# A change to a kernel

A Trainium2 kernel in raw Bass. Each change is traced through the code before it is run; then its result is given, and at the end why.

## The inputs

From the reference program:

~~~python
kernel_name = 'mk_seq_preln_d1_jaxref_r4_9157f5'
~~~

The reference program's inputs, by name, type and shape:

~~~text
L0_attn_hidden_states: float32 [2, 1024, 512]
L0_attn_residual: float32 [2, 512, 512]
L0_attn_W_in: float32 [512, 2368]
L0_attn_conv_w: float32 [1280, 4]
L0_attn_conv_b: float32 [1280]
L0_attn_A_log: float32 [64]
L0_attn_D: float32 [64]
L0_attn_dt_bias: float32 [64]
L0_attn_norm_w: float32 [1024]
L0_attn_W_out: float32 [1024, 512]
L0_attn_mup_vector: float32 [2368]
L0_ffn_gate_w: float32 [1408, 512]
L0_ffn_up_w: float32 [1408, 512]
L0_ffn_down_w: float32 [512, 1408]
L0_ffn_gate_s: float32 [1408]
L0_ffn_up_s: float32 [1408]
L0_ffn_down_s: float32 [512]
~~~

## The kernel

This version passes the check below. Parts that the changes do not touch are left out, as marked.

~~~python
import concourse.bass as bass
from concourse import mybir
from contextlib import ExitStack
import numpy as np
F32 = mybir.dt.float32
F32R = mybir.dt.float32r
I32 = mybir.dt.int32
I16 = mybir.dt.int16
ACT = mybir.ActivationFunctionType
ALU = mybir.AluOpType
P = 128
BATCH, LEN, HID = 2, 1024, 512
# ... lines 13 to 16 left out
BLOCKS = LEN // P
# ... lines 18 to 24 left out
STEPS = P // Q
GROUPS = 4
GH = HEADS // GROUPS
RING = GROUPS
# ... lines 29 to 89 left out
def mixer_phase(nc, x, w_in, w_out, packed, cum_dram, whole_dram, x1_dram, mlp_packed, down_s, hand):
    with ExitStack() as ctx:
# ... lines 92 to 129 left out
        ps_tok, ps_out = pb("ps_tok"), pb("ps_out")
# ... lines 131 to 152 left out
        step_decayed, tokd_turned, tokd_kept = sem("step_decayed"), sem("tokd_turned"), sem("tokd_kept")
        tok_turned, tok_kept, cb_made, x_turned = sem("tok_turned"), sem("tok_kept"), sem("cb_made"), sem("x_turned")
        xpad_made, xw_made, carry_made, carry_scaled, carry_added = (
            sem("xpad_made"), sem("xw_made"), sem("carry_made"), sem("carry_scaled"), sem("carry_added"))
        diffed, clamped, faded, mixed, ring_free = sem("diffed"), sem("clamped"), sem("faded"), sem("mixed"), sem("ring_free")
# ... lines 158 to 161 left out
        ss_made, gvar_made, gvar_eps, rs_made, out_made, x1_made = (
            sem("ss_made"), sem("gvar_made"), sem("gvar_eps"), sem("rs_made"), sem("out_made"), sem("x1_made"))
# ... lines 164 to 205 left out
        def _(sp):
            sp.dma_start(xin[:], x_by_block[0]).then_inc(x_in, 16)
            sp.dma_start(consts[:], packed).then_inc(consts_in, 16)
            for n in range(PIECES):
# ... lines 210 to 214 left out
                elif n < EVENTS:
# ... lines 216 to 228 left out
            def load_whole(i, first):
                sp.wait_ge(whole_out, 16 * i + 16)
                if not first:
# ... lines 232 to 234 left out
            def load_cums(i, j, g, opening=False):
                if not opening:
                    sp.wait_ge(ring_free, GROUPS * (STEPS * i + j - 1) + g + 1)
# ... lines 238 to 241 left out
            def load_res(i, j, first):
                if first:
# ... lines 244 to 256 left out
            def body(i, first, last):
                if not first:
                    store_x1(i - 1, 0)
                load_res(i, 0, first)
                for g in range(GROUPS):
                    load_cums(i, 1, g)
                if not first:
                    store_x1(i - 1, 1)
                load_res(i, 1, first)
                if i + 2 < BLOCKS:
                    load_x(i + 2)
                if not last:
# ... lines 269 to 271 left out
                    for g in range(GROUPS):
# ... lines 273 to 279 left out
            for g in range(GROUPS):
# ... lines 281 to 283 left out
            for i in range(1, BLOCKS - 1):
                body(i, False, False)
            body(BLOCKS - 1, False, True)
            sp.wait_ge(projected, EVENTS * BLOCKS)
# ... lines 288 to 299 left out
        def _(pool):
# ... lines 301 to 335 left out
            def diff(i, j, g):
                c = STEPS * i + j
                pool.wait_ge(ring_in[g], 32 * (c + 1))
                pool.wait_ge(tokd_kept, c + 1)
# ... lines 340 to 355 left out
            def rms_scale(c, j):
                pool.wait_ge(gvar_made, c + 1)
# ... lines 358 to 360 left out
            def body(i, first, last):
                for j in range(STEPS):
                    c = STEPS * i + j
                    opening, closing = first and j == 0, last and j == 1
                    if j == 0 and not last:
# ... lines 366 to 373 left out
                    if not closing:
                        for g in range(GROUPS):
                            diff(i + j, 1 - j, g)
            pool.wait_ge(filled, 4)
            for g in range(GROUPS):
                diff(0, 0, g)
            body(0, True, False)
            for i in range(1, BLOCKS - 1):
                body(i, False, False)
            body(BLOCKS - 1, False, True)
# ... lines 384 to 388 left out
            fold_squares(STEPS * BLOCKS - 1)
            rms_scale(STEPS * BLOCKS - 1, 1)
        @block.scalar
        def _(act):
# ... lines 393 to 407 left out
            def evacuate(j, e):
                act.wait_ge(projected, EVENTS * j + e + 1)
                if e == 0:
                    act.wait_ge(dt_made, j)
                    for made, part, f in ((dt_abs, dt_e, ACT.Abs), (evacuated, dt_v, ACT.Relu)):
                        for b in range(BATCH):
                            r = slice(b * HEADS, (b + 1) * HEADS)
                            last = act.activation(part[r, :], ps_proj[0][r, b * P:(b + 1) * P], f,
                                                  bias=consts[r, C_DTB:C_DTB + 1], scale=consts[r, C_MUP + PT - 1:C_MUP + PT])
                        last.then_inc(made, 1)
                    act.wait_ge(dt_abs, j + 1)
                    act.activation(dt_e[:], dt_e[:], ACT.Exp, scale=-1.0).then_inc(dt_exp, 1)
                    act.wait_ge(dt_exp, j + 1)
                    act.wait_ge(cum_made, j)
                    act.activation(dt_p[:], dt_e[:], ACT.Copy, scale=log_c[-1]).then_inc(soft_step, 1)
                    return
                if e == 1:
                    act.wait_ge(halo_kept, j)
                if e == 6:
                    act.wait_ge(gate_made, STEPS * j)
                for h, m in enumerate(event_tiles(e)):
                    src = ps_proj[e % 2][:, h * TOK:(h + 1) * TOK].rearrange("p (b t) -> p b t", b=BATCH)
                    if m < ZT:
                        made = act.activation(sz[:, m, :, :], src, ACT.Silu, scale=col(C_MUP + m))
                    else:
                        steps = cin[:, m - ZT, :, TAPS - 1:].rearrange("p (j b) t -> p b j t", b=BATCH)
                        made = act.activation(steps, src.rearrange("p b (j t) -> p b j t", j=STEPS), ACT.Copy, scale=col(C_MUP + m))
                made.then_inc(evacuated, 1)
# ... lines 436 to 461 left out
                for m in tiles:
                    act.wait_ge(tap_made, N_TAPS * j + tap_at(m, TAPS - 1) + 1)
                    act.activation(cx[:, m, :, :], cx[:, m, :, :], ACT.Silu).then_inc(conv_made, 1)
            def keep_halo(j):
                act.wait_ge(tap_made, N_TAPS * (j + 1))
                act.activation(cin[:, :, 0:BATCH, 0:TAPS - 1], cin[:, :, BATCH:, Q:], ACT.Copy).then_inc(halo_kept, 1)
            def keep_tok(c):
                act.wait_ge(tok_turned, c + 1)
                act.activation(tok[:], ps_tok[:, 0:P], ACT.Copy).then_inc(tok_kept, 1)
            def keep_tokd(i, j):
                c = STEPS * i + j
                act.wait_ge(tokd_turned, c + 1)
                act.activation(tokd[:, j, :, :].rearrange("p n h -> p (n h)"), ps_tokd, ACT.Copy).then_inc(tokd_kept, 1)
            def clamp(c, g):
                act.wait_ge(diffed, GROUPS * c + g + 1)
                act.activation(ring[:, g, :, :], ring[:, g, :, :], ACT.Relu).then_inc(clamped, 1)
            def fade(c, g):
                act.wait_ge(clamped, GROUPS * c + g + 1)
                act.activation(ring[:, g, :, :], ring[:, g, :, :], ACT.Exp, scale=-1.0).then_inc(faded, 1)
            def make_skip(i, j):
                act.wait_ge(conv_made, CT * (i + 1))
                act.wait_ge(y_made, STEPS * i + j)
                for m in range(ZT):
                    made = act.activation(skip[:, m, :], cx_step(m, j), ACT.Copy, scale=col(C_D + m))
                made.then_inc(skip_made, 1)
            def gate_hi(c):
                act.wait_ge(gate_made, c + 1)
                act.wait_ge(out_made, c)
                act.activation(g_hi[:].rearrange("p m (b t) -> p m b t", b=BATCH), ps_y_by_tile, ACT.Copy).then_inc(g_hi_made, 1)
            def square(c):
                act.wait_ge(g_split, c + 1)
                act.wait_ge(ss_made, c)
                act.activation(sq[:].rearrange("p m (b t) -> p m b t", b=BATCH), ps_y_by_tile, ACT.Square).then_inc(squared, 1)
            def mean_square(c, j):
                act.wait_ge(ss_made, c + 1)
                act.wait_ge(rs_made, c)
                act.activation(gvar[:, j:j + 1], ps_ss, ACT.Copy, scale=1.0 / D_SSM).then_inc(gvar_made, 1)
            def store_x1(i, j):
                act.wait_ge(x1_made, STEPS * i + j + 1)
                for b in range(BATCH):
                    act.dma_start(x1_by_step[STEPS * i + j, b, :, :], xres[half(b), j, :]).then_inc(x1_out[j], 16)
            def body(i, first, last):
                c = STEPS * i
                keep_tok(c)
                clamp(c, 0)
                if not first:
                    square(c - 1)
                clamp(c, 1)
                fade(c, 0)
                clamp(c, 2)
                fade(c, 1)
                clamp(c, 3)
                fade(c, 2)
                fade(c, 3)
                if not first:
                    evacuate(i, 6)
                    evacuate(i, 7)
                else:
                    for n in range(EARLY, PIECES):
                        weight_hi(n)
                    act.wait_ge(lo_made, PIECES)
                make_skip(i, 0)
                evacuate(i, 8)
                keep_tokd(i, 1)
                evacuate(i, 9)
                if not last:
                    norm_hi(i + 1, 0)
                    norm_hi(i + 1, 1)
                if not first:
                    mean_square(c - 1, 1)
                gate_hi(c)
                if not last:
                    evacuate(i + 1, 0)
                c = STEPS * i + 1
                keep_tok(c)
                clamp(c, 0)
                square(c - 1)
                clamp(c, 1)
                fade(c, 0)
                if not last:
# ... lines 542 to 557 stand in the diff
                    first_taps(i + 1, CONV_ORDER[6:8])
                    conv_silu(i + 1, CONV_ORDER[0:4])
                    evacuate(i + 1, 5)
                    first_taps(i + 1, CONV_ORDER[8:10])
                    conv_silu(i + 1, CONV_ORDER[4:8])
                mean_square(c - 1, 0)
                if not last:
                    conv_silu(i + 1, CONV_ORDER[8:10])
                    keep_halo(i + 1)
                    keep_tokd(i + 1, 0)
                gate_hi(c)
            weight_hi(0)
            weight_hi(1)
            norm_hi(0, 0)
            norm_hi(0, 1)
            for n in range(2, 6):
                weight_hi(n)
            act.wait_ge(zeroed, 7)
            evacuate(0, 0)
            evacuate(0, 1)
            first_taps(0, CONV_ORDER[0:2])
            weight_hi(6)
            evacuate(0, 2)
            first_taps(0, CONV_ORDER[2:4])
            weight_hi(7)
            make_run(0)
            evacuate(0, 3)
            first_taps(0, CONV_ORDER[4:6])
            weight_hi(8)
            evacuate(0, 4)
            first_taps(0, CONV_ORDER[6:8])
            conv_silu(0, CONV_ORDER[0:2])
            weight_hi(9)
            evacuate(0, 5)
            first_taps(0, CONV_ORDER[8:10])
            conv_silu(0, CONV_ORDER[2:4])
            weight_hi(10)
            act.wait_ge(lo_made, LANDED_Z)
            evacuate(0, 6)
            conv_silu(0, CONV_ORDER[4:6])
            evacuate(0, 7)
            conv_silu(0, CONV_ORDER[6:10])
            keep_halo(0)
            keep_tokd(0, 0)
            body(0, True, False)
            for i in range(1, BLOCKS - 1):
                body(i, False, False)
            body(BLOCKS - 1, False, True)
            c = STEPS * BLOCKS - 1
            store_x1(BLOCKS - 1, 0)
            square(c)
            def mlp_norm_hi(t):
                act.wait_ge(hand.turned, t + 1)
                act.activation(hand.xn_hi[:, :, t * P:(t + 1) * P], ps_proj[t % 2][:].rearrange("p (k t) -> p k t", k=KT),
                               ACT.Copy).then_inc(hand.xhi_made, 1)
            for t in range(TT):
                mlp_norm_hi(t)
            mean_square(c, 1)
            store_x1(BLOCKS - 1, 1)
        @block.vector
        def _(dve):
            def weight_lo(n):
                dve.wait_ge(hi_made, n + 1)
                hi, lo, raw = piece(n)
                if n < EVENTS:
                    dve.tensor_tensor(lo, raw, hi, ALU.subtract).then_inc(lo_made, 1)
                    return
                for k in range(2):
                    made = dve.scalar_tensor_tensor(lo[:, k, :], raw[:, k, :], col(C_NW + 2 * (n - EVENTS) + k),
                                                    hi[:, k, :], ALU.mult, ALU.subtract)
                made.then_inc(lo_made, 1)
            def norm_stats(j):
                dve.wait_ge(x_in, 16 * j + 16)
                for b in range(BATCH):
                    dve.bn_stats(stats[:, b, :], xin[:, b, :]).then_inc(stats_made, 1)
                dve.wait_ge(stats_made, 2 * j + 2)
                dve.sem_inc(stats_seen, 1)
                for b in range(BATCH):
                    dve.bn_aggr(moments[:, b, :], stats[:, b, :]).then_inc(moments_made, 1)
            def norm_lo(j, b):
                dve.wait_ge(xn_hi_made, 2 * j + b + 1)
                t = slice(b * P, (b + 1) * P)
                dve.tensor_tensor(xn_lo[:, :, t], ps_proj[b][:].rearrange("p (k t) -> p k t", k=KT), xn_hi[:, :, t],
                                  ALU.subtract).then_inc(xn_split, 1)
            def soft(j, n):
                dve.wait_ge(soft_step, LOGN * j + n)
                dve.scalar_tensor_tensor(dt_p[:], dt_p[:], log_c[LOGN - 1 - n], dt_e[:], ALU.add, ALU.mult).then_inc(soft_step, 1)
            def make_dt(j, opening=False):
                dve.wait_ge(soft_step, LOGN * (j + 1))
                if not opening:
# ... lines 648 to 659 left out
                dve.tensor_tensor(dts[:, TO_END, :], dts[:, TO_END, :], dts[:, DT, :], ALU.mult).then_inc(end_weighed, 1)
            def conv_tap(j, tiles, k):
                for m in tiles:
                    if k == 1:
                        dve.wait_ge(tap_first, CT * j + CONV_ORDER.index(m) + 1)
                    else:
                        dve.wait_ge(tap_made, N_TAPS * j + tap_at(m, k - 1) + 1)
                    dve.scalar_tensor_tensor(cx[:, m, :, :], cin[:, m, :, k:k + Q], col(C_CW + 4 * m + k),
                                             cx[:, m, :, :], ALU.mult, ALU.add).then_inc(tap_made, 1)
            def conv_taps(j, tiles):
                for k in range(1, TAPS):
                    conv_tap(j, tiles, k)
            def mask_cb(c):
                dve.wait_ge(tok_kept, c + 1)
                if c == 0:
                    dve.wait_ge(filled, 4)
                dve.tensor_tensor(ps_cb, ps_cb, causal[:], ALU.mult).then_inc(cb_made, 1)
            by_pair = xpad[:].rearrange("p (q o) d -> p q (o d)", o=2)
            PAIR = HEADS // 2
            def xpad_half(odd):
                at = odd * 3 * HEAD
                return by_pair[:, :, at:at + HEAD]
            def pick(by_head, odd):
                v = by_head.rearrange("p (q o) -> p q o", o=2)[:, :, odd:odd + 1]
                return v.to_broadcast([P, PAIR, HEAD])
            def by_head_half(t, odd):
                return t.rearrange("p (q o d) -> p q o d", o=2, d=HEAD)[:, :, odd, :]
            def spread_heads(j, what):
                return tokd[:, j, what, :].unsqueeze(2).to_broadcast([P, HEADS, HEAD])
            by_head = "p (h d) -> p h d"
            def make_xpad(i, j):
                c = STEPS * i + j
                dve.wait_ge(x_turned, c + 1)
                dve.wait_ge(tokd_kept, c + 1)
                dve.wait_ge(ring_free, GROUPS * c)
                for odd in range(2):
                    dve.tensor_tensor(xpad_half(odd), by_head_half(ps_x[:], odd), pick(tokd[:, j, DT, :], odd),
                                      ALU.mult).then_inc(xpad_made, 1)
            def make_xw(i, j):
                c = STEPS * i + j
                dve.wait_ge(update_made, 2 * c)
                dve.tensor_tensor(xw[:].rearrange(by_head, d=HEAD), ps_x[:].rearrange(by_head, d=HEAD), spread_heads(j, TO_END),
                                  ALU.mult).then_inc(xw_made, 1)
            def scale_carry(i, j):
                c = STEPS * i + j
                dve.wait_ge(carry_made, c + 1)
                dve.wait_ge(carry_added, c)
                dve.tensor_tensor(rows[:].rearrange(by_head, d=HEAD), ps_x[:].rearrange(by_head, d=HEAD), spread_heads(j, RUN),
                                  ALU.mult).then_inc(carry_scaled, 1)
            def mix(c, g):
                dve.wait_ge(faded, GROUPS * c + g + 1)
                dve.wait_ge(cb_made, c + 1)
                dve.tensor_tensor(ring[:, g, :, :], ring[:, g, :, :], ps_cb.unsqueeze(1).to_broadcast([P, GH, Q]),
                                  ALU.mult).then_inc(mixed, 1)
            def update_state(c, h):
                dve.wait_ge(update_made, 2 * c + h + 1)
                dve.wait_ge(state_faded, c + 1)
                s = state[:, :, h * 512:(h + 1) * 512]
                dve.tensor_tensor(s, s, ps_x[:].rearrange("p (b n) -> p b n", b=BATCH), ALU.add).then_inc(state_made, 1)
            def make_y(c):
                dve.wait_ge(ring_free, GROUPS * (c + 1))
                dve.wait_ge(skip_made, c + 1)
                dve.tensor_tensor(ps_y_by_tile, ps_y_by_tile, skip[:].rearrange("p m (b t) -> p m b t", b=BATCH),
                                  ALU.add).then_inc(y_made, 1)
            def gate(i, j):
                dve.wait_ge(y_made, STEPS * i + j + 1)
                dve.wait_ge(evacuated, EVENTS * i + EVENTS)
                dve.tensor_tensor(ps_y_by_tile, ps_y_by_tile, sz[:, :, :, half(j)], ALU.mult).then_inc(gate_made, 1)
            def gate_lo(c):
                dve.wait_ge(g_hi_made, c + 1)
                dve.tensor_tensor(g_lo[:].rearrange("p m (b t) -> p m b t", b=BATCH), ps_y_by_tile,
                                  g_hi[:].rearrange("p m (b t) -> p m b t", b=BATCH), ALU.subtract).then_inc(g_split, 1)
            def make_x1(c):
                i, j = divmod(c, STEPS)
                dve.wait_ge(out_made, c + 1)
                dve.wait_ge(rs_made, c + 1)
                dve.wait_ge(xres_in[j], 32 * i + 32)
                dve.scalar_tensor_tensor(xres[:, j, :], ps_out[:], rs[:, j:j + 1], xres[:, j, :],
                                         ALU.mult, ALU.add).then_inc(x1_made, 1)
            def body(i, first, last):
# ... lines 740 to 753 stand in the diff
                    for n in range(EARLY, PIECES):
                        weight_lo(n)
                update_state(c, 0)
                if not last:
                    norm_lo(i + 1, 0)
                    norm_lo(i + 1, 1)
                update_state(c, 1)
                make_y(c)
                gate(i, 0)
                c = STEPS * i + 1
                gate_lo(c - 1)
                if last:
                    make_x1(c - 2)
                    mask_cb(c)
                    make_xpad(i, 1)
                    make_xw(i, 1)
                    mix(c, 0)
                    scale_carry(i, 1)
                    for g in range(1, GROUPS):
                        mix(c, g)
                    mlp_stats()
                    gate_low_max()
                    mlp_normalise()
                    make_y(c)
                    gate(i, 1)
                    return
                if not first:
                    make_x1(c - 2)
                mask_cb(c)
                soft(i + 1, 1)
                make_xpad(i, 1)
                make_xw(i, 1)
                soft(i + 1, 2)
                mix(c, 0)
                scale_carry(i, 1)
                for g in range(1, GROUPS):
                    mix(c, g)
                for n in range(3, LOGN):
                    soft(i + 1, n)
                make_dt(i + 1)
                make_d(i + 1)
                make_cum(i + 1)
                conv_taps(i + 1, CONV_ORDER[0:2])
                conv_taps(i + 1, CONV_ORDER[2:4])
                update_state(c, 0)
                conv_taps(i + 1, CONV_ORDER[4:6])
                weigh_to_end(i + 1)
                conv_taps(i + 1, CONV_ORDER[6:8])
                conv_taps(i + 1, CONV_ORDER[8:10])
# ... lines 803 to 808 stand in the diff
                                  apply_absolute_value=True).then_inc(hand.low_max_made, 1)
            def gate_low_max():
                for k in range(KT):
                    dve.wait_ge(hand.gate_in, 16 * KT)
                    low_halves_max(k, hand.wg[:, k, :])
            def up_low_max():
                for k in range(KT):
                    dve.wait_ge(hand.up_in, 16 * KT)
                    low_halves_max(KT + k, hand.wu[:, k, :])
                dve.wait_ge(hand.low_max_made, 2 * KT)
                dve.tensor_reduce(hand.low_all[:, 0:1], hand.low_max[:, 0:2 * KT], mybir.AxisListType.X, ALU.max,
                                  apply_absolute_value=True).then_inc(hand.low_all_made, 1)
            def mlp_stats():
                dve.wait_ge(hand.x_in, 16)
                for t in range(TT):
                    dve.bn_stats(hand.stats[:, t, :], hand.xin[:, t, :]).then_inc(hand.stats_made, 1)
                dve.wait_ge(hand.stats_made, TT)
                dve.sem_inc(hand.stats_seen, 1)
                for t in range(TT):
                    dve.bn_aggr(hand.moments[:, t, :], hand.stats[:, t, :]).then_inc(hand.moments_made, 1)
            def mlp_normalise():
                dve.wait_ge(hand.rstd_made, 1)
                for t in range(TT):
                    dve.tensor_scalar(hand.xin[:, t, :], hand.xin[:, t, :], hand.moments[:, t, 0:1], hand.rstd[:, t:t + 1],
                                      ALU.subtract, ALU.mult).then_inc(hand.xn_made, 1)
            def mlp_norm_lo(t):
                dve.wait_ge(hand.xhi_made, t + 1)
                dve.tensor_tensor(hand.xn_lo[:, :, t * P:(t + 1) * P], ps_proj[t % 2][:].rearrange("p (k t) -> p k t", k=KT),
                                  hand.xn_hi[:, :, t * P:(t + 1) * P], ALU.subtract).then_inc(hand.split, 1)
            norm_stats(0)
            weight_lo(0)
            dve.wait_ge(rstd_made, 1)
            for b in range(BATCH):
                dve.tensor_scalar(xin[:, b, :], xin[:, b, :], moments[:, b, 0:1], rstd[:, b:b + 1],
                                  ALU.subtract, ALU.mult).then_inc(xn_made, 1)
            weight_lo(1)
            norm_lo(0, 0)
            norm_lo(0, 1)
            for n in range(2, 6):
                weight_lo(n)
            for n in range(1, LOGN):
                soft(0, n)
            make_dt(0, opening=True)
            dve.wait_ge(a_negated, 1)
            make_d(0)
            dve.wait_ge(filled, 2)
            make_cum(0, opening=True)
            conv_taps(0, CONV_ORDER[0:2])
            weight_lo(6)
            weigh_to_end(0)
            conv_taps(0, CONV_ORDER[2:4])
            weight_lo(7)
            conv_taps(0, CONV_ORDER[4:6])
            weight_lo(8)
            conv_taps(0, CONV_ORDER[6:8])
            conv_taps(0, CONV_ORDER[8:10])
# ... lines 865 to 870 stand in the diff
            body(BLOCKS - 1, False, True)
            gate_lo(STEPS * BLOCKS - 1)
            make_x1(STEPS * BLOCKS - 2)
            for t in range(TT):
                mlp_norm_lo(t)
            up_low_max()
            make_x1(STEPS * BLOCKS - 1)
            dve.wait_ge(hand.low_in, 16)
            dve.tensor_reduce(hand.low_any[:, 0:1], hand.low_row[:, 0, :], mybir.AxisListType.X, ALU.max,
                              apply_absolute_value=True).then_inc(hand.low_any_made, 1)
        @block.tensor
        def _(pe):
            def turn_xn(j, b, opening=False):
                pe.wait_ge(xn_made, 2 * j + b + 1)
                if not opening:
                    pe.wait_ge(evacuated, EVENTS * j - 1 + b)
                for k in range(KT):
                    made = pe.transpose(ps_proj[b][:, k * P:(k + 1) * P], xin[:, b, k * P:(k + 1) * P], eye[:])
                made.then_inc(xn_turned, 1)
            def project(j, e, halves=(0, 1)):
                tiles = event_tiles(e)
                for h in halves[:len(tiles)]:
                    if h == 0 and e < 2:
                        pe.wait_ge(xn_split, 2 * j + 2)
                    elif h == 0:
                        pe.wait_ge(evacuated, EVENTS * j + e - 1)
                    m = tiles[h]
                    out = ps_proj[e % 2][:, h * TOK:(h + 1) * TOK]
                    cols = slice(m * P, (m + 1) * P)
                    for k in range(KT):
                        pe.matmul(out, win_hi[:, k, cols], xn_hi[:, k, :], start=(k == 0), stop=False)
                        pe.matmul(out, win_hi[:, k, cols], xn_lo[:, k, :], start=False, stop=False)
                        made = pe.matmul(out, win_lo[:, k, cols], xn_hi[:, k, :], start=False, stop=(k == KT - 1))
                    if m == tiles[-1]:
                        made.then_inc(projected, 1)
            def turn_tokd(i, j):
# ... lines 907 to 916 stand in the diff
                                         start=True, stop=True)
                made.then_inc(tokd_turned, 1)
            def turn_tok(i, j):
# ... lines 920 to 927 stand in the diff
                made.then_inc(tok_turned, 1)
            def turn_x(i, j):
                c = STEPS * i + j
                pe.wait_ge(conv_made, CT * (i + 1))
                pe.wait_ge(state_made, STEPS * c)
                for m in range(ZT):
                    made = pe.transpose(ps_x[:, m * P:(m + 1) * P], cx_step(m, j), eye[:])
                made.then_inc(x_turned, 1)
            def carry(i, j):
                c = STEPS * i + j
                pe.wait_ge(xpad_made, 2 * c + 2)
                pe.wait_ge(xw_made, c + 1)
                for h in range(2):
                    for b in range(BATCH):
                        made = pe.matmul(ps_x[half(b), h * 512:(h + 1) * 512], cx[:, ZT + 1, BATCH * j + b, :],
                                         state[:, b, h * 512:(h + 1) * 512], start=True, stop=True)
                made.then_inc(carry_made, 1)
            def add_carry(c):
                pe.wait_ge(carry_scaled, c + 1)
                pe.wait_ge(squared, c)
                for m in range(ZT):
                    for b in range(BATCH):
                        made = pe.matmul(ps_y[:, b * 512 + m * Q:b * 512 + (m + 1) * Q], rows[half(b), m * P:(m + 1) * P], eye[half(b), half(b)],
                                         start=(m == 0), stop=False, is_transpose=True, skip_group_check=True)
                made.then_inc(carry_added, 1)
            def group(c, g):
                pe.wait_ge(mixed, GROUPS * c + g + 1)
                for q in range(2):
                    for n in range(GH // 8):
                        for pair in range(4):
                            h = 8 * n + 2 * pair + q
                            for b in range(BATCH):
                                at = b * 512 + (2 * g + n) * Q
                                made = pe.matmul(ps_y[32 * pair:32 * pair + 32, at:at + Q], xpad[half(b), g * GH + h, :],
                                                 ring[half(b), g, h, :], start=False, stop=(q == 1), skip_group_check=True)
                made.then_inc(ring_free, 1)
            def update(c, h):
                if h == 0:
                    pe.wait_ge(carry_scaled, c + 1)
                else:
                    pe.wait_ge(state_made, STEPS * c + 1)
                for b in range(BATCH):
                    made = pe.matmul(ps_x[:, b * 512:(b + 1) * 512], tok[half(b), :], xw[half(b), h * 512:(h + 1) * 512],
                                     start=True, stop=True)
                made.then_inc(update_made, 1)
            def project_out(c, tiles=range(ZT)):
                if tiles[0] == 0:
                    pe.wait_ge(g_split, c + 1)
                    pe.wait_ge(x1_made, c)
                    if isinstance(c, int) and c == 0:
                        pe.wait_ge(lo_made, PIECES)
                for k in tiles:
                    pe.matmul(ps_out[:], g_hi[:, k, :], wout_hi[:, k, :], start=(k == 0), stop=False)
                    pe.matmul(ps_out[:], g_hi[:, k, :], wout_lo[:, k, :], start=False, stop=False)
                    made = pe.matmul(ps_out[:], g_lo[:, k, :], wout_hi[:, k, :], start=False, stop=(k == ZT - 1))
                if tiles[-1] == ZT - 1:
# ... lines 984 to 992 stand in the diff
                c = STEPS * i
                turn_tok(i, 0)
                if not first:
                    project(i, 6)
                turn_x(i, 0)
                if not first:
                    project(i, 7)
                carry(i, 0)
                if not first:
                    project_out(c - 1, FIRST_HALF)
                add_carry(c)
                group(c, 0)
                if first:
                    pe.wait_ge(lo_made, EVENTS)
                project(i, 8)
                group(c, 1)
                update(c, 0)
                turn_tokd(i, 1)
                project(i, 9)
                group(c, 2)
                if not last:
                    turn_xn(i + 1, 0)
                    turn_xn(i + 1, 1)
                if not first:
                    sum_squares(c - 1)
                update(c, 1)
                group(c, 3)
                if not first:
                    project_out(c - 1, SECOND_HALF)
                if not last:
                    project(i + 1, 0)
                c = STEPS * i + 1
                turn_tok(i, 1)
                if not last:
                    project(i + 1, 1)
                turn_x(i, 1)
                if not last:
                    project(i + 1, 2)
                carry(i, 1)
                if not last:
                    project(i + 1, 3)
                add_carry(c)
                group(c, 0)
                if not last:
                    project(i + 1, 4)
                group(c, 1)
                if not last:
                    update(c, 0)
                    project(i + 1, 5)
                group(c, 2)
                project_out(c - 1, FIRST_HALF)
                sum_squares(c - 1)
                if not last:
                    update(c, 1)
                group(c, 3)
                if not last:
                    turn_tokd(i + 1, 0)
                project_out(c - 1, SECOND_HALF)
            pe.wait_ge(filled, 1)
            turn_xn(0, 0, True)
            turn_xn(0, 1, True)
            for e in range(8):
                pe.wait_ge(lo_made, e + 1)
                project(0, e)
            turn_tokd(0, 0)
            pe.wait_ge(zeroed, 9)
            body(0, True, False)
            for i in range(1, BLOCKS - 1):
                body(i, False, False)
            body(BLOCKS - 1, False, True)
            c = STEPS * BLOCKS - 1
            def mlp_turn(t):
                pe.wait_ge(hand.xn_made, t + 1)
                if t >= 2:
                    pe.wait_ge(hand.split, t - 1)
                else:
                    pe.wait_ge(evacuated, EVENTS * BLOCKS)
                for k in range(KT):
                    made = pe.transpose(ps_proj[t % 2][:, k * P:(k + 1) * P], hand.xin[:, t, k * P:(k + 1) * P], eye[:])
                made.then_inc(hand.turned, 1)
# ... lines 1073 to 1079 left out
def mlp_phase(nc, out, hand):
    with ExitStack() as ctx:
# ... lines 1082 to 1113 left out
        def _(sp):
# ... lines 1115 to 1118 left out
            for j in range(STEPS):
                sp.wait_ge(x1_out[j], 32 * BLOCKS)
            sp.wait_ge(turned, TT)
            load_x(1)
            def body(j, first, last):
                for t in range(TT):
                    if t == 1 and not (first or last):
# ... lines 1126 to 1144 left out
        def _(pool):
# ... lines 1146 to 1155 left out
            def body(j, first, last):
                if not (first or last):
# ... lines 1158 to 1171 left out
        def _(act):
# ... lines 1173 to 1181 left out
            def body(j, first, last):
                for m in range(MT):
# ... lines 1184 to 1190 left out
                    if first and m + FIRST_TILES < MT:
# ... lines 1192 to 1194 left out
                if not last:
# ... lines 1196 to 1205 left out
        def _(dve):
# ... lines 1207 to 1237 left out
            def body(j, first, last):
                for m in range(MT):
                    n = MT * j + m
                    if first and m == MT - 1:
# ... lines 1242 to 1251 left out
                    if first and m < len(hand.down_parts):
                        down_low_max(m)
                    if first and m == len(hand.down_parts):
# ... lines 1255 to 1257 left out
                    if m == 2 and not last:
                        norm(j + 1)
                    if m == 5 and not last:
# ... lines 1261 to 1264 left out
                if not last:
# ... lines 1266 to 1276 left out
        def _(pe):
# ... lines 1278 to 1302 left out
            def gate_up(j, exact, first=False):
                pe.wait_ge(split, TT * j + TT)
                for m in range(MT):
# ... lines 1306 to 1310 left out
                    if first:
# ... lines 1312 to 1314 left out
            def finish(j, last, exact):
# ... lines 1316 to 1318 left out
                if not last:
# ... lines 1320 to 1342 left out
def kernel(**inputs):
# ... lines 1344 to 1367 left out
    cum_dram = nc.dram_tensor("cum_dram", (BLOCKS, STEPS, BATCH * HEADS, Q), F32, kind="Internal").ap()
    whole_dram = nc.dram_tensor("whole_dram", (BLOCKS, BATCH * HEADS, STEPS), F32, kind="Internal").ap()
# ... lines 1370 to 1376 left out
~~~

## The check

Each version is built for the chip and then run in the instruction-level simulator with its race detector on. The run must end, and the outputs must be finite and agree with the reference within bounds. A version can fail by a data race, a semaphore race, a deadlock, NaN or inf, wrong values, a read of memory that it has not written, or a refusal by the build. The simulator fills memory that was never written with NaN and refuses most reads of bytes that still belong to an earlier tile.

## Change 1, to the kernel above

~~~diff
--- before.py
+++ after.py
@@ -542,16 +542,17 @@
                     evacuate(i + 1, 1)
                 clamp(c, 2)
                 fade(c, 1)
+                if not last:
+                    evacuate(i + 1, 2)
                 clamp(c, 3)
                 fade(c, 2)
                 fade(c, 3)
                 if not last:
-                    evacuate(i + 1, 2)
+                    evacuate(i + 1, 3)
                     first_taps(i + 1, CONV_ORDER[0:2])
                 make_skip(i, 1)
                 if not last:
                     first_taps(i + 1, CONV_ORDER[2:4])
-                    evacuate(i + 1, 3)
                     first_taps(i + 1, CONV_ORDER[4:6])
                     make_run(i + 1)
                     evacuate(i + 1, 4)
@@ -740,14 +741,13 @@
                 c = STEPS * i
                 if not first:
                     gate_lo(c - 1)
-                    make_x1(c - 2)
-                if not last:
-                    norm_stats(i + 1)
                 mask_cb(c)
                 make_xpad(i, 0)
                 make_xw(i, 0)
                 mix(c, 0)
                 scale_carry(i, 0)
+                if not first:
+                    make_x1(c - 2)
                 for g in range(1, GROUPS):
                     mix(c, g)
                 if first:
@@ -803,6 +803,8 @@
                 update_state(c, 1)
                 make_y(c)
                 gate(i, 1)
+                if i + 2 < BLOCKS:
+                    norm_stats(i + 2)
             def low_halves_max(at, raw):
                 low = raw.bitcast(I16).rearrange("p (n half) -> p n half", half=2)[:, :, 0]
                 dve.tensor_reduce(hand.low_max[:, at:at + 1], low, mybir.AxisListType.X, ALU.max,
@@ -865,6 +867,7 @@
             weight_lo(9)
             weight_lo(10)
             dve.wait_ge(zeroed, 9)
+            norm_stats(1)
             body(0, True, False)
             for i in range(1, BLOCKS - 1):
                 body(i, False, False)
@@ -907,10 +910,6 @@
                 c = STEPS * i + j
                 pe.wait_ge(end_weighed, i + 1)
                 pe.wait_ge(tokd_kept, c)
-                if j == 1:
-                    pe.wait_ge(mixed, GROUPS * c)
-                elif c >= 2:
-                    pe.wait_ge(gvar_made, c - 1)
                 for n in range(4):
                     for b in range(BATCH):
                         made = pe.matmul(ps_tokd[half(b), n * HEADS:(n + 1) * HEADS], dts[half(b), n, half(j)], eye[half(b), half(b)],
@@ -920,8 +919,6 @@
                 c = STEPS * i + j
                 pe.wait_ge(conv_made, CT * i + 2)
                 pe.wait_ge(tokd_kept, c + 1)
-                if c >= 2:
-                    pe.wait_ge(gvar_made, c - 1)
                 pe.transpose(ps_tok[:, 0:P], cx_step(ZT, j), eye[:])
                 for b in range(BATCH):
                     made = pe.matmul(ps_tok[half(b), P:P + Q], cx[:, ZT, BATCH * j + b, :], cx[:, ZT + 1, BATCH * j + b, :], start=True, stop=True)
@@ -984,9 +981,7 @@
                     made.then_inc(out_made, 1)
             def sum_squares(c):
                 pe.wait_ge(sq_folded, len(FOLDS) * (c + 1))
-                pe.wait_ge(mixed, min(GROUPS * (c + 2), GROUPS * STEPS * BLOCKS))
-                if c % STEPS == 1 and c < STEPS * BLOCKS - 1:
-                    pe.wait_ge(tokd_kept, c + 3)
+                pe.wait_ge(gvar_made, c)
                 pe.matmul(ps_ss, sq[:, 0, :], ones[:], start=True, stop=True).then_inc(ss_made, 1)
             FIRST_HALF, SECOND_HALF = range(0, ZT // 2), range(ZT // 2, ZT)
             def body(i, first, last):
~~~

### Trace

1. The diff, hunk by hunk.
   - ACT body: `evacuate(i + 1, 2)` moves ahead of `clamp(c, 3)`, and `evacuate(i + 1, 3)` moves ahead of `first_taps(..[0:2])`. They touch `ps_proj[0]`, `ps_proj[1]`, `cin` and `evacuated`.
   - DVE body: `make_x1(c - 2)` moves behind `scale_carry(i, 0)` (`ps_out`, `rs`, `xres`), and `norm_stats(i + 1)` leaves.
   - DVE body end: `norm_stats(i + 2)` is added (`xin`, `stats`, `moments`).
   - DVE prologue: `norm_stats(1)` is added.
   - PE `turn_tokd`: the waits on `mixed` and `gvar_made` go (`ps_tokd`).
   - PE `turn_tok`: the wait on `gvar_made` goes (`ps_tok`, and its columns P:P+Q).
   - PE `sum_squares`: the waits on `mixed` and `tokd_kept` go, and `gvar_made >= c` comes (`ps_ss`).

2. ACT moves. Can `evacuate(i + 1, 2)` starve?
   - It waits `projected >= 10(i+1)+3`. PE issues `project(i + 1, 2)` after `turn_x(i, 1)`, whose wait `state_made >= 2c` is met by `update_state(c-1, 1)`, earlier on DVE. The projection itself waits `evacuated >= 10(i+1)+1`, met by event 0 in the first half of the body.
   - `evacuate(i + 1, 3)` needs `carry(i, 1)` to have issued, hence `xpad_made` and `xw_made`. DVE makes those before `mix(c, 0)`, from `tokd_kept` and `update_made >= 2c`, all older. `project(i+1, 3)` also waits for event 1's evacuation, which stands earlier on ACT.
   - No later ACT instruction is needed, and the order among the evacuations is unchanged, so the `evacuated` counts hold.

3. Does the moved `make_x1(c - 2)` close a cycle? Take i=1, c=2, so it is make_x1(0).
   - PE in body 1 runs `carry(1, 0)`, then `project_out(1, FIRST_HALF)`, which waits `x1_made >= 1`, then `add_carry(2)`.
   - DVE reaches make_x1(0) after `scale_carry(1, 0)`, which needs `carry_made >= 3` (already issued on PE before project_out) and `carry_added >= 2` (step 1's).
   - `out_made >= 1` comes from body 0's end, and `rs_made >= 1` follows `mean_square(0, 0)` in ACT's body 0.
   - No cycle shows. For i=7 it is make_x1(12), and make_x1(13) still follows in the last branch, so x1 stays in order.

4. `norm_stats`: are trip counts and values intact?
   - The prologue does block 1, body 0 ends with block 2, and body 5 with block 7. Body 6 has i+2=8, which is not below 8, and body 7 returns early. Every block 0..7 is covered once.
   - Could `moments` be overwritten while pool still normalises block i+1? In body i DVE passes `norm_lo(i + 1, 1)`, which waits `xn_hi_made`. That follows `xn_turned`, and the transpose waits `xn_made` for both halves. So block i+1's normalisation is complete before norm_stats(i+2).
   - For block 1 in the prologue, block 0 was normalised by DVE itself, and `norm_lo(0, *)` waited on the chain from `xn_made`.
   - `x_in >= 16(i+3)` comes from `load_x(i + 2)`, in SP's body i behind `store_x1(i - 1, 1)`. That store needs `x1_made` 2i, given in the second half of DVE body i, ahead of the new place. The inner waits of load_x are left out.

5. Where do `ps_tokd`, `ps_ss` and `ps_cb` live? Their definitions are left out, but the printed uses bound the layout.
   - `ps_proj[0]` and `ps_proj[1]` fill one bank each with 2*TOK = 512 fp32.
   - `ps_x` is 1024 columns, two banks. `ps_y` is addressed `b * 512 + m * Q`, with 8 tiles of 64 for each b: two full banks.
   - `ps_out` holds HID = 512 fp32, one full bank. That makes seven banks, and `ps_tok` is the eighth.
   - The PSUM page of the Trainium skill gives eight banks of 512 fp32 per partition. `ps_tok` uses columns 0:128 for the transpose and P:P+Q for the product, which `mask_cb` reads as `ps_cb` straight after. So `ps_tokd` and `ps_ss` have only that bank's remainder, unless they alias a live full bank, and nothing printed orders such aliasing.

6. Is `turn_tokd(0, 1)` now ordered with DVE's reads of `ps_cb`?
   - PE body 0 runs `group(0, 0)`, `project(0, 8)`, `group(0, 1)` (waits `mixed >= 2`), `update(0, 0)` (waits `carry_scaled >= 1`), then turn_tokd(0, 1).
   - Its remaining waits are `end_weighed >= 1` and `tokd_kept >= 1`, both met before body 0 proper. The removed line demanded `mixed >= 4*1`.
   - DVE meanwhile runs mix(0, 2) and mix(0, 3), each reading `ps_cb.unsqueeze(1)` over all 128 partitions. These follow scale_carry(0,0) and mix(0,1), so they may run while PE writes `ps_tokd[half(b), ...]`, which also covers all partitions.
   - `project(0, 9)` and `group(0, 2)` stand after turn_tokd, so their waits give no help.
   - TensorE writes and VectorE reads then meet in one bank and the same quadrants. The PSUM page says such a pair raises PSUM_COLLISION even on disjoint columns, and asks for semaphore guarding by bank and quadrant. Nothing orders the two here.

7. Does the same hold at the other removed waits?
   - `sum_squares(c-1)` in body i's first half runs after group(c, 2), which waits mixed 4c+3. mix(c, 3) may still read `ps_cb` while PE writes `ps_ss`. `gvar_made >= c` speaks of ACT's older work, its reads of ps_ss among it, and not of this `mix(c, 3)`.
   - For odd c, the dropped `tokd_kept >= c + 3` leaves ACT's `keep_tokd(i, 1)` read of `ps_tokd` against the `ps_ss` write.
   - At the end of a body, turn_tokd(i+1, 0) follows `sum_squares(2i)` with no wait for `mean_square(2i, 0)`, an ACT read of ps_ss.
   - turn_tok(i, 1) follows group(c-1, 3), so the mixes are over, but mean_square(c-2, 1) on ACT is now unordered with it.

8. Does data itself survive? The columns look disjoint, and every PE write in this bank is a single start=True matmul or transpose with no accumulation across calls, so byte values need not change. The `ps_ss` overwrite itself is guarded by `gvar_made >= c`.

9. Weighing: the moves of steps 2 to 4 close with no cycle found. The removed PE waits leave several cross-engine pairs in ps_tok's bank unordered. The earliest is turn_tokd(0, 1) against mix(0, 2) and mix(0, 3), present on every schedule as a missing order. The forecast is a PSUM bank conflict reported as a data race; the residual doubt is the unseen definition of `ps_tokd`.

Verdict before the run: it fails with a data race (chance of passing: 7 in 100).

### Result

The version failed with a data race.

~~~text
PsumBankConflict: PSUM bank conflict (core 0): PE WRITE(ps_tok) and the earlier DVE READ(ps_tok) both use PSUM bank 2, partitions 0-31, and nothing orders them: the earlier instruction is DVE instruction #78 and engine PE is only synchronized with DVE instructions through #76.
Prior Instruction I-2653 : DVE TensorTensor wait:S[cb_made]>=1 out=[dt.float32@ring_set+3072:[[4096, 128], [1, 1024]]] in=[dt.float32@ring_set+3072:[[4096, 128], [1, 1024]], dt.float32@ps_tok_set+128:[[512, 128], [0, 16], [1, 64]]] op=AluOpType.mult  update:S[mixed]++1
Current Instruction I-4419 :  PE Matmult wait:S[tokd_kept]>=1 out=[dt.float32@ps_tok_set+192:[[512, 64], [1, 64]]] in=[dt.float32@eye_set:[[128, 64], [1, 64]], dt.float32@dts_set+64:[[512, 64], [1, 64]]] start_tensor_calc=True stop_tensor_calc=True tile_size=(64, 64) tile_position=(0, 0) 
~~~

## Trying a fix

Step 6 found it: I-2653, DVE #78, is `mix(0, 2)` reading `ps_cb` at column 128; I-4419 is `turn_tokd(0, 1)` writing column 192 of bank 2, while PE knows DVE only through #76. Step 7's dropped waits leave the same slip in `turn_tok` and `sum_squares`.

~~~diff
--- before.py
+++ after.py
@@ -911,4 +911,8 @@
                 pe.wait_ge(end_weighed, i + 1)
                 pe.wait_ge(tokd_kept, c)
+                if j == 1:
+                    pe.wait_ge(mixed, GROUPS * c)
+                elif c >= 2:
+                    pe.wait_ge(gvar_made, c - 1)
                 for n in range(4):
                     for b in range(BATCH):
@@ -920,4 +924,6 @@
                 pe.wait_ge(conv_made, CT * i + 2)
                 pe.wait_ge(tokd_kept, c + 1)
+                if c >= 2:
+                    pe.wait_ge(gvar_made, c - 1)
                 pe.transpose(ps_tok[:, 0:P], cx_step(ZT, j), eye[:])
                 for b in range(BATCH):
@@ -982,4 +988,7 @@
             def sum_squares(c):
                 pe.wait_ge(sq_folded, len(FOLDS) * (c + 1))
+                pe.wait_ge(mixed, min(GROUPS * (c + 2), GROUPS * STEPS * BLOCKS))
+                if c % STEPS == 1 and c < STEPS * BLOCKS - 1:
+                    pe.wait_ge(tokd_kept, c + 3)
                 pe.wait_ge(gvar_made, c)
                 pe.matmul(ps_ss, sq[:, 0, :], ones[:], start=True, stop=True).then_inc(ss_made, 1)
~~~

The patched waits put every `mix`, `keep_tokd` and `mean_square` access to the bank ahead of the PE write that follows it, and `gvar_made >= c` stays. The risk is a cycle with the moved work: `make_x1(c - 2)` now precedes `mix(c, 1)`, but it needs only `out_made` and `rs_made` of an older step, and `evacuate(i + 1, 2)` needs a projection issued earlier. The left-out Pool and SP waits keep some doubt; passing is likely. Chance of passing: 90 in 100.

The patched version passed the check.

The patch cures the fault; it was not run on a chip. The try's "is `mix(0, 2)`" is false: `ring_set+3072` is 3 × 1024, so `mix(0, 3)`. Its "needs only `out_made` and `rs_made`" omits `xres_in[0]`. The doubt rested on left-out Pool and SP lines. It gives up PE's early bank writes and keeps the moves. `turn_tok`'s wait is redundant for even c, as is the kept `gvar_made >= c`. The hunks are not proven singly.

## Why change 1 failed

The rule comes from the message and the PSUM page of the Trainium skill: two engines in one bank and quadrant must be ordered, even at disjoint columns. Before the change, `pe.wait_ge(mixed, GROUPS * c)` kept these lines apart. The page measured TensorE writes against VectorE reads as `PSUM_COLLISION` with wrong data, so on a chip the kernel would be exposed to that error and to wrong values whenever the two overlap.

The trace in hindsight. Step 6 decided it: the right removed wait and the right counts of 2 and 4, with the message's read as one of its two candidates.

False: step 7, "ACT's `keep_tokd(i, 1)` read of `ps_tokd` against the `ps_ss` write" for odd c. For i = 1 to 6, `turn_xn(i + 1, 1)` waits `evacuated` 10i+10, from `evacuate(i, 9)`, which stands behind that read on ACT's in-order queue. Only c = 13 is open.

False: step 8, "byte values need not change"; the PSUM page says colliding readers mostly get wrong data.

Step 5 inferred the shared bank, since the definitions are left out; the message confirms it for `ps_tokd`, and `ps_ss` stays unshown. Step 4 leaned on the left-out body of `norm_hi`. The patched version restores every wait named in step 7 and keeps the moves, and its pass supports steps 2 to 4.

To carry over. When a change removes waits in front of TensorE writes, list every tensor that shares the PSUM bank and a 32-partition quadrant with them, and check that each other engine's last access there is still ordered by the remaining waits, directly or through a chain, even at disjoint columns.
